# A change to a kernel

A Trainium2 kernel in raw Bass. Each change is traced through the code before it is run; then its result is given, and at the end why.

## The kernel

This version passes the check below. Lines that stand in the diff are not repeated here, as marked.

~~~python
from contextlib import ExitStack
import concourse.bass as bass
from concourse import mybir
P = 128
D = 128
BATCH = 2048
TABLES = 26
SLOTS = TABLES + 1
BLOCK_TILES = 4
BLOCKS = BATCH // (P * BLOCK_TILES)
TILES = BLOCKS * BLOCK_TILES
BLOCK = P * BLOCK_TILES
HIDDEN1, HIDDEN2 = 512, 256
M1, M2 = HIDDEN1 // P, HIDDEN2 // P
ONEHOT = [3, 4, 9, 13, 14, 17, 20, 21]
ONEHOT_ROWS = 1000
CHUNKS = 8
ACT_CHUNK = 5
ROW_PARTS = ONEHOT_ROWS // CHUNKS
NH = len(ONEHOT)
# ... lines 21 to 30 stand in the diff
TABLE_RING = 4
TABLES_AHEAD = TABLE_RING - 1
COLUMNS_FROM = [15, 19, 23, 11]
PAIR_TILES = 4
COLUMN_ROWS = [c + PAIR_TILES - 1 for c in COLUMNS_FROM]
ASIDE = 10
ASIDE_MOVES = [(7, 4, 10), (3, 4, 6), (1, 2, 2)]
FREE_ROW = QUADRANT * 3 + COLUMN_ROWS[3]
assert FREE_ROW + sum(n for _, _, n in ASIDE_MOVES) == P
K1 = PAIR_TILES + 1
F32 = mybir.dt.float32
F32R = mybir.dt.float32r
I32 = mybir.dt.int32
ALU = mybir.AluOpType
ACT = mybir.ActivationFunctionType
def dlrm_tower(nc, xT, ids, onehot_ids, row_numbers, gathered, onehot_tables, w1, b1, w2, b2, w3, out):
    with ExitStack() as ctx:
        def sb(name, shape, dt=F32):
            return ctx.enter_context(nc.sbuf_tensor(name, shape, dt))
        def psum(name, shape):
            return ctx.enter_context(nc.psum_tensor(name, shape, F32))
        def sem(name):
            return ctx.enter_context(nc.semaphore(name))
        identity = sb("identity", [P, P])
        index = [sb(f"index{h}", [P, 2 * NG], I32) for h in range(2)]
        rows = sb("rows", [P, RING, NG, D])
        features = sb("features", [P, BLOCK_TILES, P, SLOTS])
        bottom = sb("bottom", [P, BLOCK])
        bottom_hi = sb("bottom_hi", [P, BLOCK], F32R)
        bottom_lo = sb("bottom_lo", [P, BLOCK], F32R)
        row_number = sb("row_number", [P, CHUNKS + 2])
        distance = sb("distance", [P, BLOCK])
        table_raw = sb("table_raw", [P, 2, CHUNKS, D])
        table_hi = sb("table_hi", [P, TABLE_RING, CHUNKS, D], F32R)
        table_lo = sb("table_lo", [P, TABLE_RING, CHUNKS, D], F32R)
        wanted = sb("wanted", [P, 2, BLOCK], I32)
        pairs = sb("pairs", [P, 2, PAIR_TILES, P])
        aside = sb("aside", [P, 2, ASIDE, P])
        pairs_hi = sb("pairs_hi", [P, PAIR_TILES, BLOCK], F32R)
        pairs_lo = sb("pairs_lo", [P, PAIR_TILES, BLOCK], F32R)
        w1_hi = sb("w1_hi", [P, K1, HIDDEN1], F32R)
        w1_lo = sb("w1_lo", [P, K1, HIDDEN1], F32R)
        w2_hi = sb("w2_hi", [P, M1, HIDDEN2], F32R)
        w2_lo = sb("w2_lo", [P, M1, HIDDEN2], F32R)
        b1_sb = sb("b1_sb", [P, M1])
        b2_sb = sb("b2_sb", [P, M2])
        w3_sb = sb("w3_sb", [P, M2])
        h1 = sb("h1", [P, 2, BLOCK])
        y_sb = sb("y_sb", [1, BLOCK])
        onehot = sb("onehot", [P, CHUNKS, BLOCK], F32R)
        h1_hi = onehot[:, 0:M1]
        h1_lo = onehot[:, M1:2 * M1]
        h2 = aside[:, 1].rearrange("p c n -> p (c n)")[:, 0:M2 * BLOCK].rearrange("p (m n) -> p m n", m=M2)
        w1_raw = aside[:].rearrange("p r c n -> p (r c n)").rearrange("p (k n) -> p k n", k=K1)
        w2_raw = h1[:].rearrange("p r n -> p (r n)").rearrange("p (k n) -> p k n", k=M1)
        turned = psum("turned", [P, 2, GROUP, P])
        gram = psum("gram", [P, 2, P // 4, QUADRANT])
        acc = psum("acc", [P, 2, BLOCK])
        index_landed = [sem(f"index_landed{h}") for h in range(2)]
        rows_landed = [[sem(f"rows_landed{r}_{g}") for g in range(GROUPS)] for r in range(RING)]
        bottom_landed = sem("bottom_landed")
        raw_landed = [sem(f"raw_landed{r}") for r in range(2)]
        wanted_landed = [sem(f"wanted_landed{r}") for r in range(2)]
        w1_landed = sem("w1_landed")
        w2_landed = sem("w2_landed")
        small_landed = sem("small_landed")
        row_number_landed = sem("row_number_landed")
        aside_landed = [sem(f"aside_landed{r}") for r in range(2)]
        out_landed = sem("out_landed")
        identity_zero = sem("identity_zero")
        identity_ready = sem("identity_ready")
        transposed = sem("transposed")
        grammed = sem("grammed")
        onehot_used = sem("onehot_used")
        accumulated = sem("accumulated")
        turned_out = sem("turned_out")
        act_regrouped = sem("act_regrouped")
        acc_out = sem("acc_out")
        table_high = sem("table_high")
        distance_ready = sem("distance_ready")
        act_chunk_ready = sem("act_chunk_ready")
        weights_high = sem("weights_high")
        dve_regrouped = sem("dve_regrouped")
        table_split = sem("table_split")
        onehot_ready = sem("onehot_ready")
        weights_split = sem("weights_split")
        cleared = sem("cleared")
        slot0_ready = sem("slot0_ready")
        bottom_high = sem("bottom_high")
        bottom_split = sem("bottom_split")
        pairs_high = sem("pairs_high")
        pairs_split = sem("pairs_split")
        h1_high = sem("h1_high")
        h1_split = sem("h1_split")
        gate = {name: sem(f"gate_{name}") for name in ("sp", "pool", "act")}
        PRIME_TRANSPOSED = RING * GROUPS
        PRIME_TURNED = 2
        PRIME_GRAMMED = BLOCK_TILES
        PRIME_REGROUPED = 2
        PRIME_PAIRS = 2
        PRIME_H1 = 2
        PRIME_OUT = 16
# ... lines 133 to 141 stand in the diff
        def gated(eng, name, semaphore, count):
            at_least(eng, semaphore, count)
            if not isinstance(count, int):
                eng.sem_inc(gate[name], 1)
        block = ctx.enter_context(nc.Block())
# ... lines 147 to 157 stand in the diff
                             ).then_inc(wanted_landed[i % 2], 16)
            def load_bottom(b):
# ... lines 160 to 168 stand in the diff
                sp.wait_ge(act_regrouped, b * BLOCK_TILES + q + 1 + PRIME_REGROUPED)
                sp.wait_ge(dve_regrouped, b * BLOCK_TILES + q + 1 + PRIME_REGROUPED)
                row = FREE_ROW
                for c, columns, n in ASIDE_MOVES:
                    sp.dma_start(pairs[row:row + n, q % 2, 0:columns, :],
                                 aside[0:n, q % 2, c - 1:c - 1 + columns, :]).then_inc(aside_landed[q % 2], 16)
                    row += n
            sp.dma_start(index[0][:], ids[0, 0]).then_inc(index_landed[0], 16)
            load_wanted(0, 0)
            sp.dma_start(row_number[:], row_numbers).then_inc(row_number_landed, 16)
# ... lines 179 to 193 stand in the diff
                    load_wanted(b + 1, i)
                load_index(b + 1, 0)
                load_bottom(b + 1)
                move_aside(b, 0)
                move_aside(b, 1)
                load_raw(b + 1, 2)
                move_aside(b, 2)
                load_raw(b + 1, 3)
                load_wanted(b + 1, 2)
                move_aside(b, 3)
                load_raw(b + 1, 4)
                load_index(b + 1, 1)
                for i in range(3, NH):
                    load_wanted(b + 1, i)
                    if i + 2 < NH:
                        load_raw(b + 1, i + 2)
            for q in range(BLOCK_TILES):
                move_aside(BLOCKS - 1, q)
            sp.wait_ge(out_landed, 16 * BLOCKS + PRIME_OUT)
        @block.gpsimd
        def _(pool):
            pool.memset(identity[:], 0.0).then_inc(identity_zero, 1)
# ... lines 216 to 268 stand in the diff
                pe.wait_ge(act_regrouped, b * BLOCK_TILES + q - 1 + PRIME_REGROUPED)
                pe.wait_ge(dve_regrouped, b * BLOCK_TILES + q - 1 + PRIME_REGROUPED)
                for i in range(P):
                    at = QUADRANT * (i % 4)
                    last = pe.matmul(gram[at:at + GRAM, q % 2, i // 4, 0:GRAM],
                                     features[:, q, i, 0:GRAM], features[:, q, i, 1:SLOTS], start=True, stop=True)
                    if turn and (i + 1) % TURN_SAMPLES == 0 and (i + 1) // TURN_SAMPLES <= GROUPS:
                        turn((i + 1) // TURN_SAMPLES - 1)
                last.then_inc(grammed, 1)
            def product(to, w_hi, w_lo, x_hi, x_lo, first, last):
                pe.matmul(to, w_hi, x_hi, start=first, stop=False)
                pe.matmul(to, w_hi, x_lo, start=False, stop=False)
                return pe.matmul(to, w_lo, x_hi, start=False, stop=last)
            def mlp(b, fill, base, turn=None):
                pe.wait_ge(bottom_split, b + 1)
                for m in range(M1):
                    pe.wait_ge(acc_out, base + max(fill - 1, 0))
                    to = acc[:, fill % 2, :]
                    at = slice(m * P, (m + 1) * P)
                    for step, k in enumerate((PAIR_TILES, *range(PAIR_TILES))):
                        if k == 0 and m == 0:
                            pe.wait_ge(pairs_split, b * BLOCK_TILES + BLOCK_TILES + PRIME_PAIRS)
                        x_hi, x_lo = ((bottom_hi[:, :], bottom_lo[:, :]) if k == PAIR_TILES
                                      else (pairs_hi[:, k, :], pairs_lo[:, k, :]))
                        last = product(to, w1_hi[:, k, at], w1_lo[:, k, at], x_hi, x_lo,
                                       k == PAIR_TILES, k == PAIR_TILES - 1)
                        if turn and step in TURN_STEPS and m * len(TURN_STEPS) + TURN_STEPS.index(step) < GROUPS:
                            turn(m * len(TURN_STEPS) + TURN_STEPS.index(step))
                    last.then_inc(accumulated, 1)
                    fill += 1
                pe.wait_ge(acc_out, base + fill)
                at = [slice(m * P, (m + 1) * P) for m in range(M2)]
                for k, m in [(k, m) for ks in (range(M1 - 1), (M1 - 1,)) for m in range(M2) for k in ks]:
                    if m == 0:
                        pe.wait_ge(h1_split, b * M1 + k + 1 + PRIME_H1)
                    last = product(acc[:, (fill + m) % 2, :], w2_hi[:, k, at[m]], w2_lo[:, k, at[m]],
                                   h1_hi[:, k, :], h1_lo[:, k, :], k == 0, k == M1 - 1)
                    if k == M1 - 1:
                        last.then_inc(accumulated, 1)
                fill += M2
            def output_layer(fill, base):
                pe.wait_ge(acc_out, base + fill)
                for k in range(M2):
                    last = pe.matmul(acc[0:1, fill % 2, :], w3_sb[:, k:k + 1], h2[:, k, :],
                                     start=(k == 0), stop=(k == M2 - 1))
                last.then_inc(accumulated, 1)
            def first_gram(b, after_group1=None):
                def between(g):
                    transpose_group(b, 2, g)
                    if g == 1 and after_group1:
                        after_group1()
                pe.wait_ge(slot0_ready, b + 1)
                gram_tile(b, 0, between)
            def block_steps(b, more):
                gram_tile(b, 1, lambda g: transpose_group(b, 3, g))
# ... lines 324 to 344 stand in the diff
        def regroup(copy, q, quadrants):
            for s in quadrants:
                def of(n, c, columns):
                    return gram[QUADRANT * s:QUADRANT * s + n, q % 2, :, c - 1:c - 1 + columns].rearrange(
                        "f t k -> f k t")
                def to(t, start, n, columns):
                    return t[start:start + n, q % 2, 0:columns, :].rearrange("f k (t s) -> f s k t", s=4)[:, s]
                copy(to(aside, 0, ASIDE, ASIDE), of(ASIDE, 1, ASIDE))
                for j in range(4):
                    last = copy(to(pairs, QUADRANT * j, COLUMN_ROWS[j], PAIR_TILES),
                                of(COLUMN_ROWS[j], COLUMNS_FROM[j], PAIR_TILES))
            return last
        @block.scalar
        def _(act):
            act.sem_inc(turned_out, PRIME_TURNED)
            act.sem_inc(act_regrouped, PRIME_REGROUPED)
            act.sem_inc(out_landed, PRIME_OUT)
            def turned_group(b, q, g):
                if g == 0:
# ... lines 364 to 372 stand in the diff
            def regroup_tile(b, q):
                act.wait_ge(grammed, b * BLOCK_TILES + q + 1 + PRIME_GRAMMED)
# ... lines 375 to 406 stand in the diff
                    if turned_of:
                        for g in range(m * len(TURN_STEPS), min((m + 1) * len(TURN_STEPS), GROUPS)):
                            turned_of(g)
                    act.wait_ge(accumulated, base + fill + 1)
                    act.wait_ge(h1_split, b * M1 + m - 1 + PRIME_H1)
                    nc.scalar.activation(h1[:, m % 2, :], acc[:, fill % 2, :], ACT.Relu,
                                         bias=b1_sb[:, m:m + 1]).then_inc(acc_out, 1)
                    fill += 1
                for m in range(M2):
                    act.wait_ge(accumulated, base + fill + 1)
                    nc.scalar.activation(h2[:, m, :], acc[:, fill % 2, :], ACT.Relu,
                                         bias=b2_sb[:, m:m + 1]).then_inc(acc_out, 1)
                    fill += 1
            def output(b, fill, base):
                act.wait_ge(accumulated, base + fill + 1)
                act.wait_ge(out_landed, 16 * b + PRIME_OUT)
                nc.scalar.copy(y_sb[:], acc[0:1, fill % 2, :]).then_inc(acc_out, 1)
                gated(act, "act", acc_out, base + fill + 1)
                act.dma_start(out[:, bass.ds(b * BLOCK, BLOCK)], y_sb[:]).then_inc(out_landed, 16)
            def block_steps(b, more):
                for q in range(BLOCK_TILES):
                    regroup_tile(b, q)
                    if q == 0:
                        turned_tile(b, 3)
                    if more:
                        if q == 1:
                            act_chunk(b + 1, 0)
# ... lines 434 to 440 stand in the diff
                        if g == 1:
                            output(b, NH + MLP_FILLS - 1, fills_before(b))
                else:
                    mlp_out(b, 0, fills_before(b))
                    output(b, MLP_FILLS - 1, fills_before(b))
            act.dma_start(table_raw[0:ROW_PARTS, 0], onehot_tables[0].rearrange("(p c) d -> p c d", c=CHUNKS)
                          ).then_inc(raw_landed[0], 16)
            table_high_part(0, 0)
            act.wait_ge(row_number_landed, 16)
            act_chunk(0, 0)
# ... lines 451 to 466 stand in the diff
        @block.vector
        def _(dve):
            dve.sem_inc(dve_regrouped, PRIME_REGROUPED)
# ... lines 470 to 495 stand in the diff
                dve.tensor_copy(features[:, :, :, 0].rearrange("d q b -> d (q b)"), bottom[:]).then_inc(slot0_ready, 1)
            def split_bottom(b):
                dve.tensor_copy(bottom_hi[:], bottom[:]).then_inc(bottom_high, 1)
                dve.wait_ge(bottom_high, b + 1)
                dve.tensor_tensor(bottom_lo[:], bottom[:], bottom_hi[:], ALU.subtract).then_inc(bottom_split, 1)
            def regroup_tile(b, q):
                dve.wait_ge(grammed, b * BLOCK_TILES + q + 1 + PRIME_GRAMMED)
                dve.wait_ge(pairs_split, b * BLOCK_TILES + q - 1 + PRIME_PAIRS)
                regroup(dve.tensor_copy, q, range(ACT_QUADRANTS[q], 4)).then_inc(dve_regrouped, 1)
            def split_tile(b, q):
                dve.wait_ge(act_regrouped, b * BLOCK_TILES + q + 1 + PRIME_REGROUPED)
                dve.wait_ge(dve_regrouped, b * BLOCK_TILES + q + 1 + PRIME_REGROUPED)
                dve.wait_ge(aside_landed[q % 2], 16 * len(ASIDE_MOVES) * (2 * b + q // 2 + 1))
                at = slice(q * P, (q + 1) * P)
                dve.tensor_copy(pairs_hi[:, :, at], pairs[:, q % 2]).then_inc(pairs_high, 1)
                dve.wait_ge(pairs_high, b * BLOCK_TILES + q + 1)
                dve.tensor_tensor(pairs_lo[:, :, at], pairs[:, q % 2], pairs_hi[:, :, at],
                                  ALU.subtract).then_inc(pairs_split, 1)
            def split_h1(b, base):
                for m in range(M1):
                    dve.wait_ge(acc_out, base + m + 1)
                    dve.tensor_copy(h1_hi[:, m, :], h1[:, m % 2, :]).then_inc(h1_high, 1)
                    dve.wait_ge(h1_high, b * M1 + m + 1)
                    dve.tensor_tensor(h1_lo[:, m, :], h1[:, m % 2, :], h1_hi[:, m, :],
                                      ALU.subtract).then_inc(h1_split, 1)
            def block_steps(b, more):
                for q in range(BLOCK_TILES):
                    regroup_tile(b, q)
                    if more:
                        for c in range(3 * q, min(3 * q + 3, CHUNKS)):
                            onehot_chunk(b + 1, 0, c)
                    if 0 < q < 3:
                        split_tile(b, q - 1)
                    if more and q in LOW_PARTS:
                        for i in LOW_PARTS[q]:
                            table_low_part(b + 1, i)
                if more:
                    for c in range(CHUNKS):
                        onehot_chunk(b + 1, 1, c)
                    for i in range(2, TABLES_AHEAD + 1):
                        table_low_part(b + 1, i)
                    for i in range(2, NH):
                        onehots(b + 1, i)
                        if i in SPLIT_AFTER:
                            split_tile(b, SPLIT_AFTER[i])
                    split_h1(b, fills_before(b) + NH)
                    fill_slot0(b + 1)
                    split_bottom(b + 1)
                else:
                    split_tile(b, 2)
                    split_tile(b, 3)
                    split_h1(b, fills_before(b))
            LOW_PARTS = {1: (0,), 2: (1,)}
            SPLIT_AFTER = {2: 2, 4: 3}
            dve.memset(pairs[:], 0.0).then_inc(cleared, 1)
            dve.wait_ge(row_number_landed, 16)
            onehots(0, 0)
            for i in range(TABLES_AHEAD):
                table_low_part(0, i)
                if i == 1:
# ... lines 556 to 562 stand in the diff
            dve.wait_ge(weights_high, 2)
            dve.tensor_tensor(w1_lo[:], w1_raw, w1_hi[:], ALU.subtract).then_inc(weights_split, 1)
            dve.tensor_tensor(w2_lo[:], w2_raw, w2_hi[:], ALU.subtract).then_inc(weights_split, 1)
            dve.wait_ge(weights_split, 2)
            dve.wait_ge(cleared, 1)
            with dve.Fori(0, BLOCKS - 1) as b:
                block_steps(b, True)
            block_steps(BLOCKS - 1, False)
def layer1_rows():
    import numpy as np
    feature = [0] + [1 + t for t in SLOT_TABLES]
    number = {}
    for f in range(SLOTS):
        for g in range(f + 1, SLOTS):
            number[f, g] = number[g, f] = len(number) // 2
    at = np.full((P, PAIR_TILES), -1)
    for k in range(PAIR_TILES):
        for j in range(4):
            g = COLUMNS_FROM[j] + k
            for f in range(g):
                at[QUADRANT * j + f, k] = number[feature[f], feature[g]]
        row = FREE_ROW
        for c, columns, n in ASIDE_MOVES:
            if k < columns:
                for f in range(c + k):
                    at[row + f, k] = number[feature[f], feature[c + k]]
            row += n
    return at, len(number) // 2
def kernel(**inputs):
    import numpy as np
    import concourse.bacc as bacc
    from concourse.bass_utils import run_bass_kernel_spmd
    a = {name: np.asarray(v) for name, v in inputs.items()}
    at, pairs = layer1_rows()
    w1 = np.zeros((P, K1, HIDDEN1), np.float32)
    w1[:, :PAIR_TILES][at >= 0] = a["W_top1"][at[at >= 0]]
    w1[:, PAIR_TILES] = a["W_top1"][pairs:]
    row_numbers = np.arange(P * CHUNKS, dtype=np.float32).reshape(P, CHUNKS)
    row_numbers = np.concatenate([row_numbers, -row_numbers[:, ACT_CHUNK:ACT_CHUNK + 1], np.ones((P, 1), np.float32)], axis=1)
# ... lines 602 to 608 stand in the diff
        "in_w2": a["W_top2"].reshape(M1, P, HIDDEN2).transpose(1, 0, 2),
        "in_b2": a["b_top2"].reshape(M2, P).T,
        "in_w3": a["W_top3"].reshape(M2, P).T,
    }
    for f in range(TABLES):
        arrays[f"in_tbl_{f}"] = a[f"tbl_{f}"]
    arrays = {name: np.ascontiguousarray(x) for name, x in arrays.items()}
    nc = bacc.Bacc("TRN2", target_bir_lowering=False, num_devices=1)
    ap = {name: nc.dram_tensor(name, x.shape, mybir.dt.from_np(x.dtype), kind="ExternalInput").ap()
# ... lines 618 to 624 stand in the diff
    return r.results[0]["out"]
~~~

## The check

Each version is built for the chip and then run in the instruction-level simulator with its race detector on. The run must end, and the outputs must be finite and agree with the reference within bounds. A version can fail by a data race, a semaphore race, a deadlock, NaN or inf, wrong values, a read of memory that it has not written, or a refusal by the build. The simulator fills memory that was never written with NaN and refuses most reads of bytes that still belong to an earlier tile.

## Change 1, to the kernel above

~~~diff
--- before.py
+++ after.py
@@ -21,10 +21,17 @@
 GATHERED = [f for f in range(TABLES) if f not in ONEHOT]
 NG = len(GATHERED)
 SLOT_TABLES = GATHERED + ONEHOT
+EXTRA = 4
+EXTRA_TILES = 3
+EXTRA_SAMPLES = P * EXTRA_TILES
+FIRST_ONEHOT = ONEHOT + GATHERED[NG - EXTRA:]
 GROUP = 4
 GROUPS = -(-NG // GROUP)
 SIZES = [min(GROUP, NG - GROUP * g) for g in range(GROUPS)]
 BLOCK_GROUPS = BLOCK_TILES * GROUPS
+LEFT = NG - EXTRA
+FIRST_SIZES = [GROUP] * (GROUPS - 2) + [LEFT - GROUP * (GROUPS - 2) - 1, 1]
+assert all(0 < n <= m for n, m in zip(FIRST_SIZES, SIZES))
 RING = 2
 QUADRANT = 32
 GRAM = SLOTS - 1
@@ -133,9 +140,28 @@
         MLP_FILLS = M1 + M2 + 1
         ACT_QUADRANTS = (2, 3, 3, 3)
         def fills_before(b):
-            return b * (NH + MLP_FILLS) + NH
+            return b * (NH + MLP_FILLS) + NH + EXTRA
         def fills_before_round(r):
             return 0 if isinstance(r, int) and r == 0 else fills_before(r - 1)
+        def tables_of(r):
+            return NH + EXTRA if isinstance(r, int) and r == 0 else NH
+        def tables_before(r):
+            return 0 if isinstance(r, int) and r == 0 else r * NH + EXTRA
+        def landed(r, i):
+            half = i % 2
+            before = 0 if isinstance(r, int) and r == 0 else r * ((NH + 1 - half) // 2) + (EXTRA + 1 - half) // 2
+            return 16 * (before + i // 2 + 1)
+        def samples_of(r, i):
+            return slice(0, BLOCK if i < NH else EXTRA_SAMPLES)
+        def group_of(b, q, g):
+            first = isinstance(b, int) and b == 0 and q < EXTRA_TILES
+            sizes = FIRST_SIZES if first else SIZES
+            return sum(sizes[:g]), sizes[g]
+        def rows_count(b, q, g):
+            if isinstance(b, int) and b == 0 and q < EXTRA_TILES:
+                return 16 * FIRST_SIZES[g] * (q // 2 + 1)
+            short = len(range(q % 2, EXTRA_TILES, 2))
+            return 16 * (SIZES[g] * (2 * b + q // 2 + 1) - short * (SIZES[g] - FIRST_SIZES[g]))
         def at_least(eng, semaphore, count):
             if not (isinstance(count, int) and count <= 0):
                 eng.wait_ge(semaphore, count)
@@ -147,11 +173,11 @@
         @block.sync
         def _(sp):
             def load_raw(r, i):
-                at_least(sp, table_split, r * NH + (i - 1 if i >= 2 else 0))
+                at_least(sp, table_split, tables_before(r) + (i - 1 if i >= 2 else 0))
                 sp.dma_start(table_raw[0:ROW_PARTS, i % 2], onehot_tables[i].rearrange("(p c) d -> p c d", c=CHUNKS)
                              ).then_inc(raw_landed[i % 2], 16)
             def load_wanted(r, i):
-                used = r * NH + (i - 1 if i >= 2 else 0)
+                used = tables_before(r) + (i - 1 if i >= 2 else 0)
                 gated(sp, "sp", onehot_ready, used * (CHUNKS - 1))
                 gated(sp, "sp", act_chunk_ready, used)
                 sp.dma_start(wanted[:, i % 2, :], onehot_ids[i:i + 1, bass.ds(r * BLOCK, BLOCK)].to_broadcast([P, BLOCK])
@@ -160,9 +186,7 @@
                 gated(sp, "sp", bottom_split, b)
                 sp.dma_start(bottom[:], xT[:, bass.ds(b * BLOCK, BLOCK)]).then_inc(bottom_landed, 16)
             def load_index(b, h):
-                for r in range(RING):
-                    for g in range(GROUPS):
-                        gated(sp, "sp", rows_landed[r][g], 16 * SIZES[g] * (2 * (b - 1) + h + 1))
+                gated(sp, "sp", transposed, (b - 1) * BLOCK_GROUPS + (2 * h + 2) * GROUPS + PRIME_TRANSPOSED)
                 sp.dma_start(index[h][:], ids[bass.ds(b, 1), h].rearrange("o p i -> (o p) i")).then_inc(
                     index_landed[h], 16)
             def move_aside(b, q):
@@ -179,15 +203,18 @@
             load_raw(0, 1)
             load_wanted(0, 1)
             sp.dma_start(index[1][:], ids[0, 1]).then_inc(index_landed[1], 16)
-            for i in range(2, NH):
+            for i in range(2, NH + EXTRA):
                 load_raw(0, i)
                 load_wanted(0, i)
-                if i == 2:
+                if i == 3:
                     load_bottom(0)
-            sp.dma_start(w1_raw, w1).then_inc(w1_landed, 16)
-            sp.dma_start(w2_raw, w2).then_inc(w2_landed, 16)
-            for to, of in ((b1_sb, b1), (b2_sb, b2), (w3_sb, w3)):
-                sp.dma_start(to[:], of).then_inc(small_landed, 16)
+                if i == 5:
+                    sp.dma_start(w1_raw, w1).then_inc(w1_landed, 16)
+                if i == 6:
+                    sp.dma_start(w2_raw, w2).then_inc(w2_landed, 16)
+                if i == 7:
+                    for to, of in ((b1_sb, b1), (b2_sb, b2), (w3_sb, w3)):
+                        sp.dma_start(to[:], of).then_inc(small_landed, 16)
             with sp.Fori(0, BLOCKS - 1) as b:
                 for i in range(2):
                     load_raw(b + 1, i)
@@ -216,53 +243,67 @@
             pool.wait_ge(identity_zero, 1)
             pool.affine_select(out=identity[:], in_=identity[:], compare_op=ALU.not_equal, fill=1.0,
                                base=0, pattern=[[-1, P]], channel_multiplier=1).then_inc(identity_ready, 1)
-            with pool.Fori(0, BLOCKS) as b:
+            def look_up_tile(b, q):
+                if q % 2 == 0:
+                    pool.wait_ge(index_landed[q // 2], b * 16 + 16)
+                for g in range(GROUPS):
+                    if g == 0:
+                        gated(pool, "pool", transposed, b * BLOCK_GROUPS + q * GROUPS + 2)
+                    if g == 2:
+                        gated(pool, "pool", transposed, b * BLOCK_GROUPS + (q + 1) * GROUPS)
+                    first, n = group_of(b, q, g)
+                    for f in range(first, first + n):
+                        at = (q % 2) * NG + f
+                        pool.indirect_dma_start(
+                            out=rows[:, q % RING, f, :], out_offset=None, in_=gathered[f],
+                            in_offset=bass.IndirectOffsetOnAxis(ap=index[q // 2][:, at:at + 1], axis=0),
+                        ).then_inc(rows_landed[q % RING][g], 16)
+            for q in range(BLOCK_TILES):
+                look_up_tile(0, q)
+            with pool.Fori(1, BLOCKS) as b:
                 for q in range(BLOCK_TILES):
-                    if q % 2 == 0:
-                        pool.wait_ge(index_landed[q // 2], b * 16 + 16)
-                    for g in range(GROUPS):
-                        if g == 0:
-                            gated(pool, "pool", transposed, b * BLOCK_GROUPS + q * GROUPS + 2)
-                        if g == 2:
-                            gated(pool, "pool", transposed, b * BLOCK_GROUPS + (q + 1) * GROUPS)
-                        for f in range(GROUP * g, GROUP * g + SIZES[g]):
-                            at = (q % 2) * NG + f
-                            pool.indirect_dma_start(
-                                out=rows[:, q % RING, f, :], out_offset=None, in_=gathered[f],
-                                in_offset=bass.IndirectOffsetOnAxis(ap=index[q // 2][:, at:at + 1], axis=0),
-                            ).then_inc(rows_landed[q % RING][g], 16)
+                    look_up_tile(b, q)
         TURN_SAMPLES = 16
         TURN_TABLE = NH - GROUPS - 1
         TURN_STEPS = (1, 3)
+        FIRST_TURNS = {2 + n: (n // GROUPS, n % GROUPS) for n in range(2 * GROUPS)}
+        TURNS = {TURN_TABLE + g: (BLOCK_TILES, g) for g in range(GROUPS)}
         @block.tensor
         def _(pe):
             pe.sem_inc(transposed, PRIME_TRANSPOSED)
             pe.sem_inc(grammed, PRIME_GRAMMED)
             def transpose_group(b, q, g):
                 n = q * GROUPS + g
-                pe.wait_ge(rows_landed[q % RING][g], 16 * SIZES[g] * (2 * b + q // 2 + 1))
+                pe.wait_ge(rows_landed[q % RING][g], rows_count(b, q, g))
                 pe.wait_ge(turned_out, b * BLOCK_GROUPS + n - 1 + PRIME_TURNED)
-                for i in range(SIZES[g]):
-                    last = pe.transpose(turned[:, n % 2, i, :], rows[:, q % RING, GROUP * g + i, :], identity[:])
+                first, size = group_of(b, q, g)
+                for i in range(size):
+                    last = pe.transpose(turned[:, n % 2, i, :], rows[:, q % RING, first + i, :], identity[:])
                 last.then_inc(transposed, 1)
-            def onehot_lookups(r, turn=None):
-                for i in range(NH):
+            def onehot_lookups(r):
+                for i in range(tables_of(r)):
                     base = fills_before_round(r)
                     at_least(pe, acc_out, base if i == 0 else base + i - 1)
-                    at_least(pe, table_split, r * NH + i + 1)
+                    at_least(pe, table_split, tables_before(r) + i + 1)
+                    samples = samples_of(r, i)
                     for c in range(CHUNKS):
                         if c != ACT_CHUNK:
-                            pe.wait_ge(onehot_ready, (r * NH + i) * (CHUNKS - 1) + c + (1 if c < ACT_CHUNK else 0))
+                            pe.wait_ge(onehot_ready, (tables_before(r) + i) * (CHUNKS - 1) + c
+                                       + (1 if c < ACT_CHUNK else 0))
                         else:
-                            pe.wait_ge(act_chunk_ready, r * NH + i + 1)
-                        pe.matmul(acc[:, i % 2, :], table_hi[0:ROW_PARTS, i % TABLE_RING, c, :], onehot[0:ROW_PARTS, c, :],
-                                  start=(c == 0), stop=False)
-                        last = pe.matmul(acc[:, i % 2, :], table_lo[0:ROW_PARTS, i % TABLE_RING, c, :],
-                                         onehot[0:ROW_PARTS, c, :], start=False, stop=(c == CHUNKS - 1))
+                            pe.wait_ge(act_chunk_ready, tables_before(r) + i + 1)
+                        to, of = acc[:, i % 2, samples], onehot[0:ROW_PARTS, c, samples]
+                        pe.matmul(to, table_hi[0:ROW_PARTS, i % TABLE_RING, c, :], of, start=(c == 0), stop=False)
+                        last = pe.matmul(to, table_lo[0:ROW_PARTS, i % TABLE_RING, c, :], of,
+                                         start=False, stop=(c == CHUNKS - 1))
                         if c < CHUNKS - 1:
                             last.then_inc(onehot_used, 1)
-                        if turn and c == CHUNKS // 2 and 0 <= i - TURN_TABLE < GROUPS:
-                            turn(i - TURN_TABLE)
+                        if c == CHUNKS // 2:
+                            if isinstance(r, int):
+                                if i in FIRST_TURNS:
+                                    transpose_group(0, *FIRST_TURNS[i])
+                            elif i in TURNS:
+                                transpose_group(r - 1, *TURNS[i])
                     last.then_inc(accumulated, 1)
             def gram_tile(b, q, turn=None):
                 pe.wait_ge(turned_out, b * BLOCK_GROUPS + (q + 1) * GROUPS + PRIME_TURNED)
@@ -324,21 +365,18 @@
                 gram_tile(b, 2)
                 gram_tile(b, 3)
                 if more:
-                    onehot_lookups(b + 1, lambda g: transpose_group(b, BLOCK_TILES, g))
+                    onehot_lookups(b + 1)
                     mlp(b, NH, fills_before(b), lambda g: transpose_group(b, BLOCK_TILES + 1, g))
                     first_gram(b + 1, lambda: output_layer(NH + MLP_FILLS - 1, fills_before(b)))
                 else:
                     mlp(b, 0, fills_before(b))
                     output_layer(MLP_FILLS - 1, fills_before(b))
+            pe.wait_ge(identity_ready, 1)
             onehot_lookups(0)
-            pe.wait_ge(identity_ready, 1)
-            for q in range(2):
-                for g in range(GROUPS):
-                    transpose_group(0, q, g)
-            pe.wait_ge(acc_out, NH)
+            pe.wait_ge(acc_out, NH + EXTRA)
+            first_gram(0)
             pe.wait_ge(cleared, 1)
             pe.wait_ge(weights_split, 2)
-            first_gram(0)
             with pe.Fori(0, BLOCKS - 1) as b:
                 block_steps(b, True)
             block_steps(BLOCKS - 1, False)
@@ -364,9 +402,10 @@
                     act.wait_ge(grammed, b * BLOCK_TILES + q + 1 - BLOCK_TILES + PRIME_GRAMMED)
                 n = q * GROUPS + g
                 act.wait_ge(transposed, b * BLOCK_GROUPS + n + 1 + PRIME_TRANSPOSED)
-                at = 1 + GROUP * g
-                nc.scalar.copy(features[:, q % BLOCK_TILES, :, at:at + SIZES[g]].rearrange("d b f -> d f b"),
-                               turned[:, n % 2, 0:SIZES[g], :]).then_inc(turned_out, 1)
+                first, size = group_of(b, q, g)
+                nc.scalar.copy(
+                    features[:, q % BLOCK_TILES, :, 1 + first:1 + first + size].rearrange("d b f -> d f b"),
+                    turned[:, n % 2, 0:size, :]).then_inc(turned_out, 1)
             def turned_tile(b, q):
                 for g in range(GROUPS):
                     turned_group(b, q, g)
@@ -375,32 +414,38 @@
                 act.wait_ge(pairs_split, b * BLOCK_TILES + q - 1 + PRIME_PAIRS)
                 regroup(nc.scalar.copy, q, range(ACT_QUADRANTS[q])).then_inc(act_regrouped, 1)
             def table_high_part(r, i):
-                uses = (NH + 1 - i % 2) // 2
-                act.wait_ge(raw_landed[i % 2], 16 * (r * uses + i // 2 + 1))
+                act.wait_ge(raw_landed[i % 2], landed(r, i))
                 if i >= TABLE_RING:
                     act.wait_ge(accumulated, fills_before_round(r) + i + 1 - TABLE_RING)
                 nc.scalar.copy(table_hi[0:ROW_PARTS, i % TABLE_RING], table_raw[0:ROW_PARTS, i % 2]).then_inc(
                     table_high, 1)
             def act_chunk(r, i):
-                act.wait_ge(wanted_landed[i % 2], 16 * (r * ((NH + 1 - i % 2) // 2) + i // 2 + 1))
-                at_least(act, act_chunk_ready, r * NH + i)
-                nc.scalar.activation(distance[0:ROW_PARTS, :], wanted[0:ROW_PARTS, i % 2, :], ACT.Abs,
+                act.wait_ge(wanted_landed[i % 2], landed(r, i))
+                samples = samples_of(r, i)
+                at_least(act, act_chunk_ready, tables_before(r) + i)
+                nc.scalar.activation(distance[0:ROW_PARTS, samples], wanted[0:ROW_PARTS, i % 2, samples], ACT.Abs,
                                      bias=row_number[0:ROW_PARTS, CHUNKS:CHUNKS + 1]).then_inc(distance_ready, 1)
-                act.wait_ge(distance_ready, r * NH + i + 1)
+                act.wait_ge(distance_ready, tables_before(r) + i + 1)
                 if i >= 1:
-                    act.wait_ge(onehot_used, (r * NH + i - 1) * (CHUNKS - 1) + ACT_CHUNK + 1)
-                nc.scalar.activation(onehot[0:ROW_PARTS, ACT_CHUNK, :], distance[0:ROW_PARTS, :], ACT.Relu, scale=-1.0,
-                                     bias=row_number[0:ROW_PARTS, CHUNKS + 1:CHUNKS + 2]).then_inc(act_chunk_ready, 1)
-            def onehot_out(r, turned_of=None):
-                for i in range(NH):
-                    if turned_of and 0 <= i - TURN_TABLE < GROUPS:
-                        turned_of(i - TURN_TABLE)
-                    if i + 1 < NH:
+                    act.wait_ge(onehot_used, (tables_before(r) + i - 1) * (CHUNKS - 1) + ACT_CHUNK + 1)
+                nc.scalar.activation(onehot[0:ROW_PARTS, ACT_CHUNK, samples], distance[0:ROW_PARTS, samples], ACT.Relu,
+                                     scale=-1.0, bias=row_number[0:ROW_PARTS, CHUNKS + 1:CHUNKS + 2]).then_inc(
+                                         act_chunk_ready, 1)
+            def onehot_out(r):
+                for i in range(tables_of(r)):
+                    if isinstance(r, int):
+                        if i in FIRST_TURNS:
+                            turned_group(0, *FIRST_TURNS[i])
+                    elif i in TURNS:
+                        turned_group(r - 1, *TURNS[i])
+                    if i + 1 < tables_of(r):
                         act_chunk(r, i + 1)
                     act.wait_ge(accumulated, fills_before_round(r) + i + 1)
-                    nc.scalar.copy(features[:, :, :, 1 + NG + i].rearrange("d q b -> d (q b)"),
-                                   acc[:, i % 2, :]).then_inc(acc_out, 1)
-                    if i + TABLES_AHEAD < NH:
+                    slot = 1 + (NG + i if i < NH else NG - EXTRA + i - NH)
+                    samples = samples_of(r, i)
+                    nc.scalar.copy(features[:, 0:samples.stop // P, :, slot].rearrange("d q b -> d (q b)"),
+                                   acc[:, i % 2, samples]).then_inc(acc_out, 1)
+                    if i + TABLES_AHEAD < tables_of(r):
                         table_high_part(r, i + TABLES_AHEAD)
             def mlp_out(b, fill, base, turned_of=None):
                 for m in range(M1):
@@ -434,7 +479,7 @@
                         if q < TABLES_AHEAD:
                             table_high_part(b + 1, q)
                 if more:
-                    onehot_out(b + 1, lambda g: turned_group(b, BLOCK_TILES, g))
+                    onehot_out(b + 1)
                     mlp_out(b, NH, fills_before(b), lambda g: turned_group(b, BLOCK_TILES + 1, g))
                     for g in range(GROUPS):
                         turned_group(b + 1, 2, g)
@@ -451,16 +496,14 @@
             for i in range(1, TABLES_AHEAD):
                 table_high_part(0, i)
             onehot_out(0)
-            turned_tile(0, 0)
             act.wait_ge(w1_landed, 16)
             nc.scalar.copy(w1_hi[:], w1_raw).then_inc(weights_high, 1)
             act.wait_ge(w2_landed, 16)
             nc.scalar.copy(w2_hi[:], w2_raw).then_inc(weights_high, 1)
-            turned_tile(0, 1)
+            turned_tile(0, 2)
             act.wait_ge(small_landed, 3 * 16)
             act.wait_ge(cleared, 1)
             act.wait_ge(weights_split, 2)
-            turned_tile(0, 2)
             with act.Fori(0, BLOCKS - 1) as b:
                 block_steps(b, True)
             block_steps(BLOCKS - 1, False)
@@ -470,26 +513,26 @@
             dve.sem_inc(pairs_split, PRIME_PAIRS)
             dve.sem_inc(h1_split, PRIME_H1)
             def table_low_part(r, i):
-                dve.wait_ge(table_high, r * NH + i + 1)
+                dve.wait_ge(table_high, tables_before(r) + i + 1)
                 dve.tensor_tensor(table_lo[0:ROW_PARTS, i % TABLE_RING], table_raw[0:ROW_PARTS, i % 2],
                                   table_hi[0:ROW_PARTS, i % TABLE_RING], ALU.subtract).then_inc(table_split, 1)
             def onehot_chunk(r, i, c):
                 if c == ACT_CHUNK:
                     return
                 if c == 0:
-                    uses = (NH + 1 - i % 2) // 2
-                    dve.wait_ge(wanted_landed[i % 2], 16 * (r * uses + i // 2 + 1))
+                    dve.wait_ge(wanted_landed[i % 2], landed(r, i))
                 if i >= 1:
                     if c < CHUNKS - 1:
-                        dve.wait_ge(onehot_used, (r * NH + i - 1) * (CHUNKS - 1) + c + 1)
+                        dve.wait_ge(onehot_used, (tables_before(r) + i - 1) * (CHUNKS - 1) + c + 1)
                     else:
                         dve.wait_ge(accumulated, fills_before_round(r) + i)
-                dve.tensor_scalar(onehot[0:ROW_PARTS, c, :], wanted[0:ROW_PARTS, i % 2, :],
+                samples = samples_of(r, i)
+                dve.tensor_scalar(onehot[0:ROW_PARTS, c, samples], wanted[0:ROW_PARTS, i % 2, samples],
                                   row_number[0:ROW_PARTS, c:c + 1], None, ALU.is_equal).then_inc(onehot_ready, 1)
             def onehots(r, i):
                 for c in range(CHUNKS):
                     onehot_chunk(r, i, c)
-                if TABLES_AHEAD <= i + 2 < NH:
+                if TABLES_AHEAD <= i + 2 < tables_of(r):
                     table_low_part(r, i + 2)
             def fill_slot0(b):
                 dve.wait_ge(bottom_landed, 16 * (b + 1))
@@ -556,7 +599,7 @@
                     for c in range(CHUNKS):
                         onehot_chunk(0, 1, c)
             table_low_part(0, TABLES_AHEAD)
-            for i in range(2, NH):
+            for i in range(2, NH + EXTRA):
                 onehots(0, i)
             fill_slot0(0)
             split_bottom(0)
@@ -602,7 +645,7 @@
     arrays = {
         "in_xT": a["r_bottom_output"].T,
         "in_ids": a["ids"][:, GATHERED].reshape(BLOCKS, 2, 2, P, NG).transpose(0, 1, 3, 2, 4).reshape(BLOCKS, 2, P, 2 * NG),
-        "in_onehot_ids": a["ids"][:, ONEHOT].T,
+        "in_onehot_ids": a["ids"][:, FIRST_ONEHOT].T,
         "in_row_numbers": row_numbers,
         "in_w1": w1,
         "in_b1": a["b_top1"].reshape(M1, P).T,
@@ -618,7 +661,7 @@
           for name, x in arrays.items()}
     out = nc.dram_tensor("out", (BATCH, 1), F32, kind="ExternalOutput").ap()
     dlrm_tower(nc, ap["in_xT"], ap["in_ids"], ap["in_onehot_ids"], ap["in_row_numbers"],
-               [ap[f"in_tbl_{f}"] for f in GATHERED], [ap[f"in_tbl_{f}"] for f in ONEHOT],
+               [ap[f"in_tbl_{f}"] for f in GATHERED], [ap[f"in_tbl_{f}"] for f in FIRST_ONEHOT],
                ap["in_w1"], ap["in_b1"], ap["in_w2"], ap["in_b2"], ap["in_w3"],
                out.rearrange("n o -> o n"))
     r = run_bass_kernel_spmd(nc, [arrays], core_ids=[0])
~~~

### Trace

1. The hunks in order.
- Constants: EXTRA=4, EXTRA_TILES=3, EXTRA_SAMPLES=384, FIRST_ONEHOT, LEFT=14, FIRST_SIZES.
- Helpers: fills_before gains EXTRA; tables_of, tables_before, landed, samples_of, group_of and rows_count are new.
- SP: new counts; load_index waits on transposed, not rows_landed; twelve prologue tables with the bottom and weight loads among them.
- Pool: block 0 peeled, Fori(1, BLOCKS).
- PE: transposes of tiles 0 and 1 inside onehot_lookups(0); cleared and weights_split waited for after first_gram(0).
- ACT: counts, partial samples, turned groups inside onehot_out(0).
- DVE: counts, partial samples, loop to NH + EXTRA.
- Host: onehot ids and tables from FIRST_ONEHOT.

2. Constants. NH=8, NG=18, GROUPS=5, SIZES=[4,4,4,4,2]. FIRST_SIZES=[4,4,4,1,1], sum 14, and the assert holds. GATHERED[14:] is tables 22 to 25. The load `rearrange("(p c) d -> p c d", c=CHUNKS)` into 125 partitions needs 1000 rows in each. The row counts of those tables are not printed, so this remains a residual risk only.

3. Are all feature slots of block 0 filled? Tiles 0 to 2 gather f=0..13, with groups starting at 0, 4, 8, 12, 13, giving slots 1..14. Lookups i=8..11 give slot 1+14+i-8 = 15..18 for `features[:, 0:3, :, slot]`. Lookups i=0..7 give slots 19..26 for 512 samples. Tile 3 has q=3, so group_of gives SIZES and slots 1..18. DVE fills slot 0. Rows 14..17 of the first three tiles are neither gathered nor read. Every slot has one writer.

4. rows_count. Tiles 0 and 2 use half 0, 1 and 3 half 1. Group 3: tile 0 waits 16, tile 2 waits 32. Tile 4 (register b=0, q=4) waits 16*(4*3 - 2*3)=96, and the DMAs give 1+1+4=6, so 96. Half 1: tile 3 waits 16*(8-3)=80, from 1+4; tile 5 waits 16*(12-3)=144, from 1+4+4. Group 4: tile 3 has 16*(4-1)=48, from 1+2. At b=3, q=3 the count is 16*(4*8-3)=464, from seven full tiles and one short. Exact counts, with Pool's waits on `transposed` ahead of the next gathers on the same semaphore, prevent an early pass.

5. Can a gather overwrite rows still being transposed? Pool waits q*5+2 at g=0 against a prime of 10; for tile 2 that is 12, groups 0 and 1 of tile 0. At g=2 it waits 15, all of tile 0. Tile 3 writes rows 12..17 only after 20, all of tile 1. The changed boundaries lie in groups 3 and 4, behind the full wait. Peeled block 0 and Fori from 1 continue the counts: b=1, q=0 waits 22.

6. Does load_index overwrite index[h] while gathers read it? For block b+1, h=0, it waits b*20+10+10, so tiles 0 and 1 of block b are transposed; h=1 waits b*20+30, tiles 2 and 3. Each increment on PE follows its rows_landed wait with the full total. The Trainium skill says the full DMA count means all data landed, so those gathers have finished with their indices. For h=1, SP stands after move_aside(b, 3), and tile 3 is transposed during gram 1; no cycle.

7. Table counts. tables_before(1)=12. raw_landed per half in round 0 is 6 loads, and landed(1, 0)=16*(4+2+1)=112, the seventh load. landed(1, 7)=16*(6+3+1)=160, correct. For i=11 in round 0, landed is 16*6=96. load_raw(1, 0) waits table_split 12. onehot_ready at round 1, chunk 0 is 12*7+1=85; chunk 6 is 90. onehot_used for i=1, c=5 in round 1 is 12*7+6=90. All agree with seven increments per table.

8. Accumulator fills. Round 0 makes fills 0..11, and fills_before(0)=12. Round 1 starts at acc slot 0 after acc_out 12. A block adds 15, ending at local fill 14 in slot 0, while the next round starts in slot 0 again; `base if i == 0` waits for every evacuation. For i=8..11, start=True clears a bank's written bits per the Trainium skill's PSUM page; only columns 0:384 are written, accumulated and copied, so leftover columns are not consumed.

9. Deadlock between PE turns and ACT? FIRST_TURNS maps i=2..11 to groups 0..9. ACT at i=2 first waits transposed 11. PE gives it after chunk 4 of table 2. PE needs acc_out 1 (ACT iteration 0), act_chunk_ready for table 1 (ACT iteration 0), table_split 3, and DVE chunks 0..4. None needs ACT past its wait. At i=7, PE needs acc_out 6, given at ACT iteration 5, and table_split 8: table 7's high part came at ACT iteration 4, its low part after DVE onehots(0, 5). At i=11, turned_out 10 is needed by group 9: prime 2 plus groups 0..7, done at ACT iteration 9. The chain moves forward.

10. Does SP stall the last tables? load_raw(0, 11) waits table_split 10, the split of table 9, made after onehots(0, 7). load_wanted(0, 11) waits onehot_ready 70, tables 0..9. The weight DMAs at i=5 and 6 write aside and h1 through views that nothing uses before the weight copies. Regrouping on ACT and DVE begins after weights_split 2, so the aliases close.

11. PE's moved waits. first_gram(0) now precedes cleared and weights_split. It touches features, gram, rows, identity and turned only; cleared concerns pairs. It has acc_out 12, slot0_ready 1 and turned_out 7 for tile 0. Transposing tile 2 group 0 needs turned_out 11; group 2 needs 13, which requires ACT's turned_tile(0, 2) to reach group 0. ACT precedes that only with w1 and w2 copies, whose DMAs are already queued. Its first features wait is grammed 2+1-4+4=3, below the prime of 4. No cycle.

12. Short-sample operands. DVE writes onehot[..., 0:384] from wanted; ACT writes distance[0:384] and reads the same range; PE reads `c, samples`. Round 1's chunk 0 of onehot is rewritten after DVE's grammed wait for tile 0, behind all of PE's lookups. DVE's low parts are 0..2 and 3 explicit, then i+2 for i=2..9, covering 4..11 once. table_hi slot i%4 is reused after accumulated i-3. ACT's `act_chunk_ready` wait protects distance, 12 at round 1.

13. Later rounds. The loop's r is b+1, not an int, so TURNS gives tables 2..6 groups (r-1, 4, g), the same coordinates that PE and ACT used through the removed lambdas. first_gram(b+1) uses q=2 with a register, hence SIZES, correct from block 1. onehot_ids has 12 rows, and later rounds read rows 0..7.

14. Weighing. No count or alias fails on paper. The riskiest new access is the index overwrite ordered through transposed; PE's full-total rows_landed wait ahead of each transpose closes it. What is left is the unprinted row count of tables 22 to 25. The forecast is a pass.

Verdict before the run: it passes the check (chance of passing: 85 in 100).

### Result

The version passed the check.

## Why change 1 passed

A near version failed with a semaphore race:

~~~text
SemaphoreRace: SP (I-170) waits for semaphore $105 rows_landed0_3 >= 144, which can be met by Pool (I-779) (incremented it to 112), Pool (I-782) (incremented it to 128), Pool (I-785) (incremented it to 144) and also by Pool (I-782) (incremented it to 128), Pool (I-785) (incremented it to 144), Pool (I-788) (incremented it to 160): on hardware the wait may pass after either.
~~~

From that version to this one:

~~~diff
--- before.py
+++ after.py
@@ -187,8 +187,5 @@
                 sp.dma_start(bottom[:], xT[:, bass.ds(b * BLOCK, BLOCK)]).then_inc(bottom_landed, 16)
             def load_index(b, h):
-                for r in range(RING):
-                    for g in range(GROUPS):
-                        more = SIZES[g] - FIRST_SIZES[g] if (h, r) == (0, 0) else 0
-                        gated(sp, "sp", rows_landed[r][g], rows_count(b - 1, 2 * h + r, g) + 16 * more)
+                gated(sp, "sp", transposed, (b - 1) * BLOCK_GROUPS + (2 * h + 2) * GROUPS + PRIME_TRANSPOSED)
                 sp.dma_start(index[h][:], ids[bass.ds(b, 1), h].rearrange("o p i -> (o p) i")).then_inc(
                     index_landed[h], 16)
~~~

The easiest break is SP's reuse of `index[h]` while gathers may still read it. The passing version guards it with `gated(sp, "sp", transposed, (b - 1) * BLOCK_GROUPS + (2 * h + 2) * GROUPS + PRIME_TRANSPOSED)`. PE raises `transposed` one group at a time, each after waiting for the full `rows_count` of that group, so all gathers that read the index half have landed.

The near version waited on the DMA counts themselves. For (h, r) = (0, 0) it added `16 * more`, where more = 4 - 1 = 3 in group 3. With b - 1 = 0 this gives 16 * (4 - 6 + 3) = 16, exact for tile 0. With b - 1 = 1 it gives 16 * (12 - 6 + 3) = 144, though the total after block 1's tile 0 is 96. Tile 2 of that block raises the same semaphore by four gathers, 96 to 160, so 144 means any three of four. The message shows this: I-779, I-782, I-785 or I-782, I-785, I-788 on `rows_landed0_3`. SP I-170 is this wait: SP waits on `rows_landed` only in `load_index`, and for tile half 0 and group 3 only (h, r) = (0, 0) with b - 1 = 1 gives 144, since (h, r) = (1, 0) gives 32, 160 and 288.

The rule comes from the message: a wait must not be met by different sets of increments. The DMA skill page agrees that gathers finish independently and that an intermediate value does not say which bytes landed.

The trace in hindsight. The forecast was right. Step 6 decided it: it took the `transposed` counts b*20+20 and b*20+30 and tied them to PE's full `rows_landed` waits. Step 4 supplied the exact totals, and its 96 for block 1's tile 0 is the value that the near version's 144 missed. Step 2 left open the row counts of tables 22 to 25, which come from the inputs and are not printed; the result settles that doubt for the tested inputs, since the build and the comparison both passed. Step 9's and step 11's claims that the waits form no cycle are settled for the simulator; a chip run is not run.

To carry over. When one round of a loop gets fewer DMAs per semaphore, recompute each wait on that semaphore for a later trip as well as the first: a correction that is exact for the first trip can land in the middle of a later batch. A wait on a consumer's ordered counter is sound if that consumer first waits for each batch's full total, and that wait cannot be met by different sets of increments.
